# A change to a kernel

A Trainium2 kernel in Tile. Each change is traced through the code before it is run; then its result is given, and at the end why.

## The kernel

This version passes the check below.

~~~python
from contextlib import ExitStack
import concourse.bass as bass
import concourse.tile as tile
from concourse import mybir
from concourse.masks import make_identity
from concourse._compat import with_exitstack
FP = mybir.dt.float32
I32 = mybir.dt.int32
AF = mybir.ActivationFunctionType
ALU = mybir.AluOpType
AX = mybir.AxisListType
PSUM = bass.MemoryType.PSUM
DRAM = bass.MemoryType.DRAM
EPS = 1e-5
@with_exitstack
def kernel_body(
    ctx: ExitStack,
    tc: tile.TileContext,
    x: bass.AP,
    src: bass.AP,
    dst: bass.AP,
    weight: bass.AP,
    attn_l: bass.AP,
    attn_r: bass.AP,
    router_w: bass.AP,
    w1: bass.AP,
    b1: bass.AP,
    w2: bass.AP,
    b2: bass.AP,
    out: bass.AP,
):
    nc = tc.nc
    N, D = x.shape
    H, OC = attn_l.shape
    NE, _, F = w1.shape
    P = 125
    NT = N // P
    GT = 10
    NG = NT // GT
    BLOCKS = [(0, 4), (4, 3), (7, 3)]
    DC = D // 128
    FC = F // 128
    HD = H * OC
    assert N == P * NT and NT == NG * GT and HD == D and NE == 8
    const = ctx.enter_context(tc.tile_pool(name="const", bufs=1))
    big = ctx.enter_context(tc.tile_pool(name="big", bufs=2))
    work = ctx.enter_context(tc.tile_pool(name="work", bufs=3))
    small = ctx.enter_context(tc.tile_pool(name="small", bufs=2))
    ps_t = ctx.enter_context(tc.tile_pool(name="ps_t", bufs=2, space=PSUM))
    ps_h = ctx.enter_context(tc.tile_pool(name="ps_h", bufs=3, space=PSUM))
    ps_y = ctx.enter_context(tc.tile_pool(name="ps_y", bufs=3, space=PSUM))
    dram = ctx.enter_context(tc.tile_pool(name="dram", bufs=1, space=DRAM))
    x_v = x.rearrange("(p t) d -> p t d", p=P)
    out_v = out.rearrange("(p t) d -> p t d", p=P)
    xs = []
    for g in range(NG):
        xg_t = const.tile([P, GT, D], FP, name=f"x{g}")
        xs.append(xg_t)
    w_sb = const.tile([128, DC, HD + 2 * H], FP, name="w_sb")
    att = const.tile([128, 2, HD], FP, name="att")
    rows = const.tile([2 * NE, D], FP, name="rows")
    b2_sb = const.tile([NE, D], FP, name="b2_sb")
    src_sb = const.tile([P, NT], I32, name="src_sb")
    dst_sb = const.tile([P, NT], I32, name="dst_sb")
    w1_sb = [const.tile([128, DC, F], FP, name=f"w1_{e}") for e in range(NE)]
    w2_sb = [const.tile([128, FC, D], FP, name=f"w2_{e}") for e in range(NE)]
    nc.sync.dma_start(xs[0], x_v[:, 0:GT, :])
    nc.scalar.dma_start(w_sb[:, :, :HD], weight.rearrange("(c p) f -> p c f", p=128))
    for k, a in enumerate((attn_r, attn_l)):
        nc.scalar.dma_start(
            att[:, k, :], bass.AP(tensor=a.tensor, offset=a.offset, ap=[[0, 128], [1, HD]])
        )
    for g in range(1, NG):
        nc.sync.dma_start(xs[g], x_v[:, g * GT : (g + 1) * GT, :])
    nc.scalar.dma_start(dst_sb, dst[0:N].rearrange("(p t) -> p t", t=NT))
    nc.scalar.dma_start(src_sb, src[0:N].rearrange("(p t) -> p t", t=NT))
    nc.scalar.dma_start(rows[0:NE, :], router_w)
    nc.scalar.dma_start(rows[NE : 2 * NE, :], b1)
    nc.scalar.dma_start(b2_sb, b2)
    for e in range(NE):
        nc.sync.dma_start(w1_sb[e], w1[e].rearrange("(c p) f -> p c f", p=128))
        nc.sync.dma_start(w2_sb[e], w2[e].rearrange("(c p) f -> p c f", p=128))
    ident = const.tile([128, 128], FP, name="ident")
    make_identity(nc, ident)
    eps_c = const.tile([P, 1], FP, name="eps_c")
    nc.vector.memset(eps_c, EPS)
    order = const.tile([P, GT, NE], FP, name="order")
    nc.gpsimd.iota(
        order, pattern=[[0, GT], [-1, NE]], base=NE, channel_multiplier=0,
        allow_small_or_imprecise_dtypes=True,
    )
    for c in range(DC):
        wa = work.tile([128, 2, HD], FP, name="wa")
        nc.vector.tensor_mul(
            wa, att, w_sb[:, c, :HD].rearrange("p (k f) -> p k f", k=1).to_broadcast([128, 2, HD])
        )
        nc.vector.tensor_reduce(
            w_sb[:, c, HD:],
            wa.rearrange("p k (h d) -> p (k h) d", d=OC),
            AX.X,
            ALU.add,
        )
    rT = const.tile([128, DC, 2 * NE], FP, name="rT")
    def load_rows():
        for c in range(DC):
            pr = ps_t.tile([128, 2 * NE], FP, name="pr", tag="t")
            nc.tensor.transpose(
                pr, rows[:, c * 128 : (c + 1) * 128], ident[: 2 * NE, : 2 * NE]
            )
            nc.vector.tensor_copy(rT[:, c, :], pr)
    xt_tab = dram.tile([N, HD + H], FP, name="xt_tab")
    al_tab = dram.tile([N, H], FP, name="al_tab")
    al_sb = const.tile([P, NT, H], FP, name="al_sb")
    def layernorm(dest, of):
        stats = small.tile([P, GT, 6], FP, name="stats")
        mv = small.tile([P, GT, 2], FP, name="mv")
        for i in range(GT):
            nc.vector.bn_stats(stats[:, i, :], of[:, i, :])
        for i in range(GT):
            nc.vector.bn_aggr(mv[:, i, :], stats[:, i, :])
        std = small.tile([P, GT], FP, name="std")
        nc.scalar.activation(std, mv[:, :, 1], AF.Sqrt, bias=eps_c)
        rstd = small.tile([P, GT], FP, name="rstd")
        nc.vector.reciprocal(rstd, std)
        for i in range(GT):
            nc.vector.tensor_scalar(
                dest[:, i, :], of[:, i, :], mv[:, i, 0:1], rstd[:, i : i + 1],
                ALU.subtract, ALU.mult,
            )
    def transposed(rows_of, copies):
        tT = big.tile([128, DC, GT * P], FP, name="tT")
        for b0, n in BLOCKS:
            for c in range(DC):
                pt = ps_t.tile([128, n * P], FP, name="pt", tag="t")
                for i in range(n):
                    nc.tensor.transpose(
                        pt[:, i * P : (i + 1) * P],
                        rows_of[:, b0 + i, c * 128 : (c + 1) * 128],
                        ident[:P, :P],
                    )
                copies(tT[:, c, b0 * P : (b0 + n) * P], pt)
        return tT
    xt_v = xt_tab.rearrange("(p t) d -> p t d", p=P)
    for g in range(NG):
        xn = big.tile([P, GT, D], FP, name="xn", tag="tok")
        layernorm(xn, xs[g])
        xnT = transposed(xn, nc.scalar.copy)
        st = big.tile([P, GT, HD + H], FP, name="st", tag="feat")
        for i in range(GT):
            px = ps_y.tile([P, HD + 2 * H], FP, name="px", tag="y")
            for c in range(DC):
                nc.tensor.matmul(
                    px, xnT[:, c, i * P : (i + 1) * P], w_sb[:, c, :],
                    start=(c == 0), stop=(c == DC - 1),
                )
            nc.scalar.copy(st[:, i, :], px[:, : HD + H])
            nc.vector.tensor_copy(al_sb[:, g * GT + i, :], px[:, HD + H :])
        nc.sync.dma_start(xt_v[:, g * GT : (g + 1) * GT, :], st)
    nc.sync.dma_start(al_tab.rearrange("(p t) h -> p t h", p=P), al_sb)
    load_rows()
    def softmax(dest, of, n):
        m = small.tile([P, GT], FP, name="sm_m")
        nc.vector.tensor_reduce(m, of, AX.X, ALU.max)
        d = small.tile([P, GT, n], FP, name=f"sm_d{n}")
        nc.vector.tensor_tensor(d, of, wide(m, n), ALU.subtract)
        ex = small.tile([P, GT, n], FP, name=f"sm_e{n}")
        nc.scalar.activation(ex, d, AF.Exp)
        s = small.tile([P, GT], FP, name="sm_s")
        nc.vector.tensor_reduce(s, ex, AX.X, ALU.add)
        r = small.tile([P, GT], FP, name="sm_r")
        nc.vector.reciprocal(r, s)
        nc.vector.tensor_tensor(dest, ex, wide(r, n), ALU.mult)
    def wide(v, n):
        return v.rearrange("p (t k) -> p t k", k=1).to_broadcast([P, GT, n])
    gathered, prepared = {}, {}
    def gather(g):
        xg = big.tile([P, GT, HD + H], FP, name="xg", tag="feat")
        ag = small.tile([P, GT, H], FP, name="ag")
        for i in range(GT):
            t = g * GT + i
            nc.gpsimd.indirect_dma_start(
                out=ag[:, i, :], out_offset=None, in_=al_tab[:, :],
                in_offset=bass.IndirectOffsetOnAxis(ap=src_sb[:, t : t + 1], axis=0),
            )
            nc.gpsimd.indirect_dma_start(
                out=xg[:, i, :], out_offset=None, in_=xt_tab[:, :],
                in_offset=bass.IndirectOffsetOnAxis(ap=dst_sb[:, t : t + 1], axis=0),
            )
        gathered[g] = xg, ag
    def attend(g):
        xg, ag = gathered.pop(g)
        z = small.tile([P, GT, H], FP, name="z")
        nc.vector.tensor_tensor(z, ag, xg[:, :, HD:], ALU.add)
        lr = small.tile([P, GT, H], FP, name="lr")
        nc.vector.scalar_tensor_tensor(lr, z, 0.01, z, op0=ALU.mult, op1=ALU.max)
        alpha = small.tile([P, GT, H], FP, name="alpha")
        softmax(alpha, lr, H)
        prod = big.tile([P, GT, D], FP, name="prod", bufs=1)
        for i in range(GT):
            nc.vector.tensor_tensor(
                prod[:, i, :].rearrange("p (h d) -> p h d", d=OC),
                xg[:, i, :HD].rearrange("p (h d) -> p h d", d=OC),
                alpha[:, i, :].rearrange("p (h d) -> p h d", d=1).to_broadcast([P, H, OC]),
                ALU.mult,
            )
        tmp = small.tile([P, GT, OC], FP, name="tmp")
        for i in range(GT):
            nc.vector.tensor_reduce(
                tmp[:, i, :], prod[:, i, :].rearrange("p (h d) -> p d h", d=OC), AX.X, ALU.add
            )
        for i in range(GT):
            xv = xs[g][:, i, :].rearrange("p (h d) -> p h d", d=OC)
            nc.vector.tensor_tensor(
                xv, xv,
                tmp[:, i, :].rearrange("p (h d) -> p h d", h=1).to_broadcast([P, H, OC]),
                ALU.add,
            )
    def route(g):
        tok = big.tile([P, GT, D], FP, name="tok", tag="tok")
        layernorm(tok, xs[g])
        tT = transposed(tok, nc.vector.tensor_copy)
        pl = ps_t.tile([P, GT, NE], FP, name="pl", tag="t")
        for i in range(GT):
            for c in range(DC):
                nc.tensor.matmul(
                    pl[:, i, :], tT[:, c, i * P : (i + 1) * P], rT[:, c, :NE],
                    start=(c == 0), stop=(c == DC - 1),
                )
        logits = small.tile([P, GT, NE], FP, name="logits")
        nc.vector.tensor_copy(logits, pl)
        p = small.tile([P, GT, NE], FP, name="probs")
        softmax(p, logits, NE)
        def first_of_largest(v, k):
            m = small.tile([P, GT], FP, name=f"top{k}")
            nc.vector.tensor_reduce(m, v, AX.X, ALU.max)
            eq = small.tile([P, GT, NE], FP, name=f"eq{k}")
            nc.vector.tensor_tensor(eq, v, wide(m, NE), ALU.is_equal)
            nc.vector.tensor_tensor(eq, eq, order, ALU.mult)
            f = small.tile([P, GT], FP, name=f"first{k}")
            nc.vector.tensor_reduce(f, eq, AX.X, ALU.max)
            oh = small.tile([P, GT, NE], FP, name=f"oh{k}")
            nc.vector.tensor_tensor(oh, order, wide(f, NE), ALU.is_equal)
            return m, oh
        m1, oh1 = first_of_largest(p, 1)
        rest = small.tile([P, GT, NE], FP, name="rest")
        nc.vector.scalar_tensor_tensor(rest, oh1, -2.0, p, op0=ALU.mult, op1=ALU.add)
        m2, oh2 = first_of_largest(rest, 2)
        den = small.tile([P, GT], FP, name="den")
        nc.vector.tensor_tensor(den, m1, m2, ALU.add)
        nc.vector.tensor_scalar(den, den, 1e-12, None, ALU.max)
        rden = small.tile([P, GT], FP, name="rden")
        nc.vector.reciprocal(rden, den)
        comb = small.tile([P, GT, NE], FP, name="comb")
        nc.vector.tensor_tensor(comb, oh1, oh2, ALU.add)
        nc.vector.tensor_tensor(comb, comb, p, ALU.mult)
        nc.vector.tensor_tensor(comb, comb, wide(rden, NE), ALU.mult)
        prepared[g] = tok, tT, comb
    def begin_sum(g):
        tok, tT, comb = prepared[g]
        for b0, n in BLOCKS:
            pc = ps_t.tile([NE, n * P], FP, name="pc", tag="t")
            for i in range(n):
                nc.tensor.transpose(
                    pc[:, i * P : (i + 1) * P], comb[:, b0 + i, :], ident[:P, :P]
                )
            cT = small.tile([NE, n * P], FP, name="cT", bufs=2)
            nc.vector.tensor_copy(cT, pc)
            for i in range(n):
                xv = xs[g][:, b0 + i, :]
                nc.vector.tensor_add(xv, xv, tok[:, b0 + i, :])
                pb = ps_y.tile([P, D], FP, name="pb", tag="y")
                nc.tensor.matmul(
                    pb, cT[:, i * P : (i + 1) * P], b2_sb, start=True, stop=True
                )
                nc.vector.tensor_add(xv, xv, pb)
    def hidden(g, blk, e):
        tT = prepared[g][1]
        b0, n = BLOCKS[blk]
        hT = work.tile([128, FC, n * P], FP, name="hT")
        for f in range(FC):
            ph = ps_h.tile([128, n * P], FP, name="ph", tag="h")
            for c in range(DC):
                nc.tensor.matmul(
                    ph, w1_sb[e][:, c, f * 128 : (f + 1) * 128],
                    tT[:, c, b0 * P : (b0 + n) * P],
                    start=(c == 0), stop=(c == DC - 1),
                )
            nc.scalar.activation(hT[:, f, :], ph, AF.Gelu, bias=rT[:, f, NE + e : NE + e + 1])
        return hT
    def project(g, blk, e, hT):
        comb = prepared[g][2]
        b0, n = BLOCKS[blk]
        for i in range(n):
            py = ps_y.tile([P, D], FP, name="py", tag="y")
            for f in range(FC):
                nc.tensor.matmul(
                    py, hT[:, f, i * P : (i + 1) * P], w2_sb[e][:, f, :],
                    start=(f == 0), stop=(f == FC - 1),
                )
            xv = xs[g][:, b0 + i, :]
            nc.vector.scalar_tensor_tensor(
                xv, py, comb[:, b0 + i, e : e + 1], xv, op0=ALU.mult, op1=ALU.add
            )
        if e == NE - 1:
            t0 = g * GT + b0
            nc.sync.dma_start(out_v[:, t0 : t0 + n, :], xs[g][:, b0 : b0 + n, :])
    gather(0)
    gather(1)
    attend(0)
    route(0)
    begin_sum(0)
    waiting = None
    for g in range(NG):
        for blk in range(len(BLOCKS)):
            for e in range(NE):
                hT = hidden(g, blk, e)
                if waiting is not None:
                    project(*waiting)
                waiting = g, blk, e, hT
                if g + 1 < NG:
                    if (blk, e) == (0, 1):
                        attend(g + 1)
                        if g + 2 < NG:
                            gather(g + 2)
                    if (blk, e) == (1, 1):
                        route(g + 1)
                    if (blk, e) == (2, 1):
                        begin_sum(g + 1)
    project(*waiting)
_INS = [
    "x", "src", "dst", "L0_gnn_weight", "L0_gnn_attn_l", "L0_gnn_attn_r", "L0_ffn_router_w",
    "L0_ffn_w1", "L0_ffn_b1", "L0_ffn_w2", "L0_ffn_b2",
]
_OUTS = [((6250, 256), "float32")]
def kernel(**inputs):
    import numpy as _np
    import concourse.bacc as _bacc
    import concourse.tile as _tile
    from concourse import mybir as _mybir
    from concourse.bass_utils import run_bass_kernel_spmd as _run
    nc = _bacc.Bacc("TRN2", target_bir_lowering=False, num_devices=1)
    arrays, args = {}, []
    for name in _INS:
        a = _np.ascontiguousarray(inputs[name])
        arrays[f"in_{name}_dram"] = a
        args.append(nc.dram_tensor(f"in_{name}_dram", a.shape, _mybir.dt.from_np(a.dtype), kind="ExternalInput").ap())
    for i, (shape, dtype) in enumerate(_OUTS):
        dt = _mybir.dt.from_np(_np.dtype(dtype))
        args.append(nc.dram_tensor(f"out_{i}_dram", shape, dt, kind="ExternalOutput").ap())
    with _tile.TileContext(nc) as tc:
        kernel_body(tc, *args)
    r = _run(nc, [arrays], core_ids=[0])
    got = tuple(r.results[0][f"out_{i}_dram"] for i in range(len(_OUTS)))
    return got[0]
~~~

## The check

Each version is built for the chip and then run in the instruction-level simulator with its race detector on. The run must end, and the outputs must be finite and agree with the reference within bounds. A version can fail by a data race, a semaphore race, a deadlock, NaN or inf, wrong values, a read of memory that it has not written, or a refusal by the build. The simulator fills memory that was never written with NaN and refuses most reads of bytes that still belong to an earlier tile. Tile gives a tile its slot at its first write; tiles of one tag take their slots in the order in which the code first writes them, while other ready work may be reordered; a deadlock over slots is found when the kernel is built. The race detector takes semaphore waits and drains, with what follows from them, as order. Queue order serves between TensorE's matmuls and transposes, except in the row-tile case below; on another engine it does not order a compute instruction's write after an earlier compute instruction's read, whatever the distance. It also counts as data races, when nothing orders them, two engines on one PSUM bank and 32-partition quadrant, reads included; two matmuls from different row tiles of one tiling mode into one bank and quadrant; and two Pool instructions in which different Q7 cores both read or both write the same 16 partitions, the cores being counted from each operand's start partition. A wait on an engine's compute instruction covers its earlier compute instructions. Most reads of SBUF or PSUM bytes last written under another tensor's name are refused, padding included.

## Change 1, to the kernel above

~~~diff
--- before.py
+++ after.py
@@ -4,6 +4,7 @@
 from concourse import mybir
 from concourse.masks import make_identity
 from concourse._compat import with_exitstack
+from concourse.ap import dram_disjoint_views
 FP = mybir.dt.float32
 I32 = mybir.dt.int32
 AF = mybir.ActivationFunctionType
@@ -39,47 +40,44 @@
     NG = NT // GT
     BLOCKS = [(0, 4), (4, 3), (7, 3)]
     DC = D // 128
-    FC = F // 128
     HD = H * OC
-    assert N == P * NT and NT == NG * GT and HD == D and NE == 8
+    NPAIR = NE * (NE - 1) // 2
+    TS = 128
+    NS = (N + NPAIR * (TS - 1)) // TS
+    R = D + 8
+    SCALE, SHIFT, CA, CB, ID = range(D, D + 5)
+    NOBODY = 1 << 20
+    assert N == P * NT and NT == NG * GT and HD == D and F == D and NE == 8 and NS <= P
     const = ctx.enter_context(tc.tile_pool(name="const", bufs=1))
     big = ctx.enter_context(tc.tile_pool(name="big", bufs=2))
     work = ctx.enter_context(tc.tile_pool(name="work", bufs=3))
     small = ctx.enter_context(tc.tile_pool(name="small", bufs=2))
-    ps_t = ctx.enter_context(tc.tile_pool(name="ps_t", bufs=2, space=PSUM))
-    ps_h = ctx.enter_context(tc.tile_pool(name="ps_h", bufs=3, space=PSUM))
-    ps_y = ctx.enter_context(tc.tile_pool(name="ps_y", bufs=3, space=PSUM))
+    ps = ctx.enter_context(tc.tile_pool(name="ps", bufs=2, space=PSUM))
     dram = ctx.enter_context(tc.tile_pool(name="dram", bufs=1, space=DRAM))
     x_v = x.rearrange("(p t) d -> p t d", p=P)
-    out_v = out.rearrange("(p t) d -> p t d", p=P)
     xs = []
     for g in range(NG):
-        xg_t = const.tile([P, GT, D], FP, name=f"x{g}")
+        xg_t = const.tile([P, GT, R], FP, name=f"x{g}")
         xs.append(xg_t)
     w_sb = const.tile([128, DC, HD + 2 * H], FP, name="w_sb")
-    att = const.tile([128, 2, HD], FP, name="att")
-    rows = const.tile([2 * NE, D], FP, name="rows")
-    b2_sb = const.tile([NE, D], FP, name="b2_sb")
+    att = work.tile([128, 2, HD], FP, name="att", bufs=1)
+    rows = const.tile([NE, D], FP, name="rows")
     src_sb = const.tile([P, NT], I32, name="src_sb")
     dst_sb = const.tile([P, NT], I32, name="dst_sb")
-    w1_sb = [const.tile([128, DC, F], FP, name=f"w1_{e}") for e in range(NE)]
-    w2_sb = [const.tile([128, FC, D], FP, name=f"w2_{e}") for e in range(NE)]
-    nc.sync.dma_start(xs[0], x_v[:, 0:GT, :])
+    we = const.tile([128, 4, NE * D], FP, name="we")
+    w_0 = big.tile([128, NE * D], FP, name="w_0", tag="feat")
+    b2_all = const.tile([128, NE * D], FP, name="b2_all")
+    nc.sync.dma_start(xs[0][:, :, :D], x_v[:, 0:GT, :])
     nc.scalar.dma_start(w_sb[:, :, :HD], weight.rearrange("(c p) f -> p c f", p=128))
     for k, a in enumerate((attn_r, attn_l)):
         nc.scalar.dma_start(
             att[:, k, :], bass.AP(tensor=a.tensor, offset=a.offset, ap=[[0, 128], [1, HD]])
         )
     for g in range(1, NG):
-        nc.sync.dma_start(xs[g], x_v[:, g * GT : (g + 1) * GT, :])
+        nc.sync.dma_start(xs[g][:, :, :D], x_v[:, g * GT : (g + 1) * GT, :])
     nc.scalar.dma_start(dst_sb, dst[0:N].rearrange("(p t) -> p t", t=NT))
     nc.scalar.dma_start(src_sb, src[0:N].rearrange("(p t) -> p t", t=NT))
-    nc.scalar.dma_start(rows[0:NE, :], router_w)
-    nc.scalar.dma_start(rows[NE : 2 * NE, :], b1)
-    nc.scalar.dma_start(b2_sb, b2)
-    for e in range(NE):
-        nc.sync.dma_start(w1_sb[e], w1[e].rearrange("(c p) f -> p c f", p=128))
-        nc.sync.dma_start(w2_sb[e], w2[e].rearrange("(c p) f -> p c f", p=128))
+    nc.scalar.dma_start(rows, router_w)
     ident = const.tile([128, 128], FP, name="ident")
     make_identity(nc, ident)
     eps_c = const.tile([P, 1], FP, name="eps_c")
@@ -89,8 +87,71 @@
         order, pattern=[[0, GT], [-1, NE]], base=NE, channel_multiplier=0,
         allow_small_or_imprecise_dtypes=True,
     )
+    pairs = const.tile([P, GT, NPAIR], FP, name="pairs")
+    nc.gpsimd.iota(
+        pairs, pattern=[[0, GT], [1, NPAIR]], base=0, channel_multiplier=0,
+        allow_small_or_imprecise_dtypes=True,
+    )
+    begins = const.tile([NS, 2, NPAIR], FP, name="begins")
+    for u in range(2, NE + 1):
+        i = (u - 1) * (u - 2) // 2
+        nc.gpsimd.memset(begins[:, 0, i : i + u - 1], float((NE - u) * D))
+        nc.gpsimd.iota(
+            begins[:, 1, i : i + u - 1], pattern=[[-D, u - 1]], base=(NE - 1) * D,
+            channel_multiplier=0, allow_small_or_imprecise_dtypes=True,
+        )
+    number = const.tile([NS, 1], FP, name="number")
+    nc.gpsimd.iota(
+        number, pattern=[[0, 1]], base=0, channel_multiplier=1,
+        allow_small_or_imprecise_dtypes=True,
+    )
+    ones_128 = const.tile([128, 128], FP, name="ones")
+    nc.gpsimd.memset(ones_128, 1.0)
+    ones = ones_128[:P, :P]
+    before = const.tile([P, P], FP, name="before")
+    nc.gpsimd.affine_select(
+        before, ones, pattern=[[1, P]], compare_op=ALU.is_gt, fill=0.0, base=0,
+        channel_multiplier=-1,
+    )
+    for g in range(NG):
+        nc.gpsimd.iota(
+            xs[g][:, :, ID : ID + 1].bitcast(I32), pattern=[[1, GT], [1, 1]], base=g * GT,
+            channel_multiplier=NT,
+        )
+    table = dram.tile([NS * TS, R], FP, name="table")
+    empty = const.tile([128, R], FP, name="empty")
+    nc.gpsimd.memset(empty, 0.0)
+    nc.gpsimd.memset(empty[:, ID : ID + 1].bitcast(I32), NOBODY)
+    nc.sync.dma_start(
+        table.rearrange("(p s) r -> p s r", p=128),
+        empty.rearrange("p (s r) -> p s r", s=1).to_broadcast([128, NS, R]),
+    )
+    for k in range(2):
+        nc.sync.dma_start(
+            we[:, 2 + k, :].rearrange("p (e f) -> p e f", f=D),
+            w2[:, k * 128 : (k + 1) * 128, :].rearrange("e p f -> p e f"),
+        )
+    nc.sync.dma_start(
+        we[:, 0, :].rearrange("p (e f) -> p e f", f=F),
+        w1[:, 1:129, :].rearrange("e p f -> p e f"),
+    )
+    for p0, p1 in ((0, 112), (112, 127)):
+        nc.sync.dma_start(
+            we[p0:p1, 1, :].rearrange("p (e f) -> p e f", f=F),
+            w1[:, 129 + p0 : 129 + p1, :].rearrange("e p f -> p e f"),
+        )
+    nc.scalar.dma_start(
+        w_0.rearrange("p (e f) -> p e f", f=F),
+        bass.AP(tensor=w1.tensor, offset=w1.offset, ap=[[0, 128], [D * F, NE], [1, F]]),
+    )
+    nc.scalar.dma_start(
+        b2_all, bass.AP(tensor=b2.tensor, offset=b2.offset, ap=[[0, 128], [1, NE * D]])
+    )
+    for k, n in ((0, 128), (1, 127)):
+        nc.gpsimd.tensor_tensor(we[:n, k, :], we[:n, k, :], w_0[:n, :], ALU.subtract)
+    nc.sync.dma_start(we[127:128, 1, :], b1.rearrange("(o e) f -> o (e f)", o=1))
     for c in range(DC):
-        wa = work.tile([128, 2, HD], FP, name="wa")
+        wa = work.tile([128, 2, HD], FP, name="wa", bufs=1)
         nc.vector.tensor_mul(
             wa, att, w_sb[:, c, :HD].rearrange("p (k f) -> p k f", k=1).to_broadcast([128, 2, HD])
         )
@@ -100,38 +161,43 @@
             AX.X,
             ALU.add,
         )
-    rT = const.tile([128, DC, 2 * NE], FP, name="rT")
+    pm = ps.tile([128, HD + 2 * H], FP, name="pm", tag="y")
+    for c in range(DC):
+        nc.tensor.matmul(pm, ones_128, w_sb[:, c, :], start=(c == 0), stop=(c == DC - 1))
+    for c in range(DC):
+        nc.vector.scalar_tensor_tensor(
+            w_sb[:, c, :], pm, -1.0 / D, w_sb[:, c, :], op0=ALU.mult, op1=ALU.add
+        )
+    rT = const.tile([128, DC, NE], FP, name="rT")
     def load_rows():
+        mean = const.tile([NE, 1], FP, name="mean")
+        nc.vector.tensor_reduce(mean, rows, AX.X, ALU.add)
+        nc.vector.tensor_scalar(mean, mean, 1.0 / D, None, ALU.mult)
+        nc.vector.tensor_scalar(rows, rows, mean, None, ALU.subtract)
         for c in range(DC):
-            pr = ps_t.tile([128, 2 * NE], FP, name="pr", tag="t")
-            nc.tensor.transpose(
-                pr, rows[:, c * 128 : (c + 1) * 128], ident[: 2 * NE, : 2 * NE]
-            )
+            pr = ps.tile([128, NE], FP, name="pr", tag="t")
+            nc.tensor.transpose(pr, rows[:, c * 128 : (c + 1) * 128], ident[:NE, :NE])
             nc.vector.tensor_copy(rT[:, c, :], pr)
     xt_tab = dram.tile([N, HD + H], FP, name="xt_tab")
     al_tab = dram.tile([N, H], FP, name="al_tab")
     al_sb = const.tile([P, NT, H], FP, name="al_sb")
-    def layernorm(dest, of):
+    def statistics(of):
         stats = small.tile([P, GT, 6], FP, name="stats")
         mv = small.tile([P, GT, 2], FP, name="mv")
         for i in range(GT):
-            nc.vector.bn_stats(stats[:, i, :], of[:, i, :])
+            nc.vector.bn_stats(stats[:, i, :], of[:, i, :D])
         for i in range(GT):
             nc.vector.bn_aggr(mv[:, i, :], stats[:, i, :])
         std = small.tile([P, GT], FP, name="std")
         nc.scalar.activation(std, mv[:, :, 1], AF.Sqrt, bias=eps_c)
         rstd = small.tile([P, GT], FP, name="rstd")
         nc.vector.reciprocal(rstd, std)
-        for i in range(GT):
-            nc.vector.tensor_scalar(
-                dest[:, i, :], of[:, i, :], mv[:, i, 0:1], rstd[:, i : i + 1],
-                ALU.subtract, ALU.mult,
-            )
+        return mv, rstd
     def transposed(rows_of, copies):
         tT = big.tile([128, DC, GT * P], FP, name="tT")
         for b0, n in BLOCKS:
             for c in range(DC):
-                pt = ps_t.tile([128, n * P], FP, name="pt", tag="t")
+                pt = ps.tile([128, n * P], FP, name="pt", tag="t")
                 for i in range(n):
                     nc.tensor.transpose(
                         pt[:, i * P : (i + 1) * P],
@@ -142,37 +208,38 @@
         return tT
     xt_v = xt_tab.rearrange("(p t) d -> p t d", p=P)
     for g in range(NG):
-        xn = big.tile([P, GT, D], FP, name="xn", tag="tok")
-        layernorm(xn, xs[g])
-        xnT = transposed(xn, nc.scalar.copy)
+        _, rstd = statistics(xs[g])
+        xT = transposed(xs[g], nc.scalar.copy)
         st = big.tile([P, GT, HD + H], FP, name="st", tag="feat")
         for i in range(GT):
-            px = ps_y.tile([P, HD + 2 * H], FP, name="px", tag="y")
+            px = ps.tile([P, HD + 2 * H], FP, name="px", tag="y")
             for c in range(DC):
                 nc.tensor.matmul(
-                    px, xnT[:, c, i * P : (i + 1) * P], w_sb[:, c, :],
+                    px, xT[:, c, i * P : (i + 1) * P], w_sb[:, c, :],
                     start=(c == 0), stop=(c == DC - 1),
                 )
-            nc.scalar.copy(st[:, i, :], px[:, : HD + H])
-            nc.vector.tensor_copy(al_sb[:, g * GT + i, :], px[:, HD + H :])
+            nc.scalar.activation(
+                st[:, i, :], px[:, : HD + H], AF.Copy, scale=rstd[:, i : i + 1]
+            )
+            nc.vector.tensor_scalar(
+                al_sb[:, g * GT + i, :], px[:, HD + H :], rstd[:, i : i + 1], None, ALU.mult
+            )
         nc.sync.dma_start(xt_v[:, g * GT : (g + 1) * GT, :], st)
     nc.sync.dma_start(al_tab.rearrange("(p t) h -> p t h", p=P), al_sb)
     load_rows()
-    def softmax(dest, of, n):
+    def wide(v, n):
+        return v.rearrange("p (t k) -> p t k", k=1).to_broadcast([v.shape[0], v.shape[1], n])
+    def long(v):
+        return v.rearrange("p (t k) -> p t k", t=1).to_broadcast([v.shape[0], GT, v.shape[1]])
+    def exponents(of, n):
         m = small.tile([P, GT], FP, name="sm_m")
         nc.vector.tensor_reduce(m, of, AX.X, ALU.max)
         d = small.tile([P, GT, n], FP, name=f"sm_d{n}")
         nc.vector.tensor_tensor(d, of, wide(m, n), ALU.subtract)
         ex = small.tile([P, GT, n], FP, name=f"sm_e{n}")
         nc.scalar.activation(ex, d, AF.Exp)
-        s = small.tile([P, GT], FP, name="sm_s")
-        nc.vector.tensor_reduce(s, ex, AX.X, ALU.add)
-        r = small.tile([P, GT], FP, name="sm_r")
-        nc.vector.reciprocal(r, s)
-        nc.vector.tensor_tensor(dest, ex, wide(r, n), ALU.mult)
-    def wide(v, n):
-        return v.rearrange("p (t k) -> p t k", k=1).to_broadcast([P, GT, n])
-    gathered, prepared = {}, {}
+        return d, ex
+    gathered = {}
     def gather(g):
         xg = big.tile([P, GT, HD + H], FP, name="xg", tag="feat")
         ag = small.tile([P, GT, H], FP, name="ag")
@@ -193,8 +260,13 @@
         nc.vector.tensor_tensor(z, ag, xg[:, :, HD:], ALU.add)
         lr = small.tile([P, GT, H], FP, name="lr")
         nc.vector.scalar_tensor_tensor(lr, z, 0.01, z, op0=ALU.mult, op1=ALU.max)
+        _, ex = exponents(lr, H)
+        s = small.tile([P, GT], FP, name="sm_s")
+        nc.vector.tensor_reduce(s, ex, AX.X, ALU.add)
+        r = small.tile([P, GT], FP, name="sm_r")
+        nc.vector.reciprocal(r, s)
         alpha = small.tile([P, GT, H], FP, name="alpha")
-        softmax(alpha, lr, H)
+        nc.vector.tensor_tensor(alpha, ex, wide(r, H), ALU.mult)
         prod = big.tile([P, GT, D], FP, name="prod", bufs=1)
         for i in range(GT):
             nc.vector.tensor_tensor(
@@ -209,124 +281,247 @@
                 tmp[:, i, :], prod[:, i, :].rearrange("p (h d) -> p d h", d=OC), AX.X, ALU.add
             )
         for i in range(GT):
-            xv = xs[g][:, i, :].rearrange("p (h d) -> p h d", d=OC)
+            xv = xs[g][:, i, :D].rearrange("p (h d) -> p h d", d=OC)
             nc.vector.tensor_tensor(
                 xv, xv,
                 tmp[:, i, :].rearrange("p (h d) -> p h d", h=1).to_broadcast([P, H, OC]),
                 ALU.add,
             )
+    count = const.tile([P, NPAIR], FP, name="count0")
+    nc.vector.memset(count, 0.0)
+    held = const.tile([P, NPAIR], FP, name="held0")
+    nc.vector.memset(held, 0.0)
+    shift = const.tile([P, NPAIR], FP, name="shift0")
+    nc.vector.memset(shift, 0.0)
+    given = const.tile([P, 1], FP, name="given0")
+    nc.vector.memset(given, 0.0)
+    owner = const.tile([NS, NPAIR], FP, name="owner")
+    nc.vector.memset(owner, 0.0)
+    places = dram_disjoint_views(table, NT)
+    def tiny(name):
+        return small.tile([P, GT], FP, name=name)
     def route(g):
-        tok = big.tile([P, GT, D], FP, name="tok", tag="tok")
-        layernorm(tok, xs[g])
-        tT = transposed(tok, nc.vector.tensor_copy)
-        pl = ps_t.tile([P, GT, NE], FP, name="pl", tag="t")
+        x1 = xs[g]
+        mv, rstd = statistics(x1)
+        nc.vector.tensor_copy(x1[:, :, SCALE], rstd)
+        nc.vector.scalar_tensor_tensor(
+            x1[:, :, SHIFT], mv[:, :, 0], -1.0, rstd, op0=ALU.mult, op1=ALU.mult
+        )
+        tT = transposed(x1, nc.scalar.copy)
+        pl = ps.tile([P, GT, NE], FP, name="pl", tag="r")
         for i in range(GT):
             for c in range(DC):
                 nc.tensor.matmul(
-                    pl[:, i, :], tT[:, c, i * P : (i + 1) * P], rT[:, c, :NE],
+                    pl[:, i, :], tT[:, c, i * P : (i + 1) * P], rT[:, c, :],
                     start=(c == 0), stop=(c == DC - 1),
                 )
         logits = small.tile([P, GT, NE], FP, name="logits")
-        nc.vector.tensor_copy(logits, pl)
-        p = small.tile([P, GT, NE], FP, name="probs")
-        softmax(p, logits, NE)
-        def first_of_largest(v, k):
-            m = small.tile([P, GT], FP, name=f"top{k}")
-            nc.vector.tensor_reduce(m, v, AX.X, ALU.max)
-            eq = small.tile([P, GT, NE], FP, name=f"eq{k}")
-            nc.vector.tensor_tensor(eq, v, wide(m, NE), ALU.is_equal)
-            nc.vector.tensor_tensor(eq, eq, order, ALU.mult)
-            f = small.tile([P, GT], FP, name=f"first{k}")
-            nc.vector.tensor_reduce(f, eq, AX.X, ALU.max)
-            oh = small.tile([P, GT, NE], FP, name=f"oh{k}")
-            nc.vector.tensor_tensor(oh, order, wide(f, NE), ALU.is_equal)
-            return m, oh
-        m1, oh1 = first_of_largest(p, 1)
+        nc.vector.tensor_tensor(logits, pl, wide(rstd, NE), ALU.mult)
+        d, ex = exponents(logits, NE)
+        eq1 = small.tile([P, GT, NE], FP, name="eq1")
+        nc.vector.scalar_tensor_tensor(eq1, d, 0.0, order, op0=ALU.is_equal, op1=ALU.mult)
+        f1 = tiny("f1")
+        nc.vector.tensor_reduce(f1, eq1, AX.X, ALU.max)
+        oh1 = small.tile([P, GT, NE], FP, name="oh1")
+        nc.vector.tensor_tensor(oh1, order, wide(f1, NE), ALU.is_equal)
         rest = small.tile([P, GT, NE], FP, name="rest")
-        nc.vector.scalar_tensor_tensor(rest, oh1, -2.0, p, op0=ALU.mult, op1=ALU.add)
-        m2, oh2 = first_of_largest(rest, 2)
-        den = small.tile([P, GT], FP, name="den")
-        nc.vector.tensor_tensor(den, m1, m2, ALU.add)
-        nc.vector.tensor_scalar(den, den, 1e-12, None, ALU.max)
-        rden = small.tile([P, GT], FP, name="rden")
-        nc.vector.reciprocal(rden, den)
-        comb = small.tile([P, GT, NE], FP, name="comb")
-        nc.vector.tensor_tensor(comb, oh1, oh2, ALU.add)
-        nc.vector.tensor_tensor(comb, comb, p, ALU.mult)
-        nc.vector.tensor_tensor(comb, comb, wide(rden, NE), ALU.mult)
-        prepared[g] = tok, tT, comb
-    def begin_sum(g):
-        tok, tT, comb = prepared[g]
-        for b0, n in BLOCKS:
-            pc = ps_t.tile([NE, n * P], FP, name="pc", tag="t")
+        nc.vector.scalar_tensor_tensor(rest, oh1, -2.0, ex, op0=ALU.mult, op1=ALU.add)
+        m2 = tiny("m2")
+        nc.vector.tensor_reduce(m2, rest, AX.X, ALU.max)
+        eq2 = small.tile([P, GT, NE], FP, name="eq2")
+        nc.vector.tensor_tensor(eq2, rest, wide(m2, NE), ALU.is_equal)
+        nc.vector.tensor_tensor(eq2, eq2, order, ALU.mult)
+        f2 = tiny("f2")
+        nc.vector.tensor_reduce(f2, eq2, AX.X, ALU.max)
+        s1 = tiny("s1")
+        nc.vector.tensor_scalar(s1, m2, 1.0, None, ALU.add)
+        nc.vector.reciprocal(s1, s1)
+        s2 = tiny("s2")
+        nc.vector.tensor_tensor(s2, m2, s1, ALU.mult)
+        first = tiny("first")
+        nc.vector.tensor_tensor(first, f1, f2, ALU.is_gt)
+        a1 = tiny("a1")
+        nc.vector.tensor_tensor(a1, first, s1, ALU.mult)
+        a2 = tiny("a2")
+        nc.vector.scalar_tensor_tensor(a2, first, 0.0, s2, op0=ALU.is_equal, op1=ALU.mult)
+        nc.vector.tensor_tensor(x1[:, :, CA], a1, a2, ALU.add)
+        nc.vector.tensor_tensor(a1, first, s2, ALU.mult)
+        nc.vector.scalar_tensor_tensor(a2, first, 0.0, s1, op0=ALU.is_equal, op1=ALU.mult)
+        nc.vector.tensor_tensor(x1[:, :, CB], a1, a2, ALU.add)
+        u = tiny("u")
+        nc.vector.tensor_tensor(u, f1, f2, ALU.max)
+        v = tiny("v")
+        nc.vector.tensor_tensor(v, f1, f2, ALU.min)
+        nc.vector.tensor_scalar(u, u, -1.5, None, ALU.add)
+        w = tiny("w")
+        nc.vector.scalar_tensor_tensor(w, u, 0.5, u, op0=ALU.mult, op1=ALU.mult)
+        pair = tiny("pair")
+        nc.vector.scalar_tensor_tensor(pair, w, -1.125, v, op0=ALU.add, op1=ALU.add)
+        mine = small.tile([P, GT, NPAIR], FP, name="mine")
+        nc.vector.tensor_tensor(mine, pairs, wide(pair, NPAIR), ALU.is_equal)
+        return mine
+    def place(g, mine):
+        nonlocal count, held, shift, given
+        ahead = small.tile([P, NPAIR], FP, name="ahead")
+        nc.vector.tensor_tensor(ahead, count, shift, ALU.add)
+        rank = ps.tile([P, GT, NPAIR], FP, name="rank", tag="h")
+        nc.tensor.matmul(rank, before, mine, start=True, stop=False)
+        nc.tensor.matmul(rank, ident[:P, :P], long(ahead), start=False, stop=False)
+        for i in range(GT - 1):
+            n = GT - 1 - i
+            nc.tensor.matmul(
+                rank[:, i + 1 :, :], ones,
+                mine[:, i : i + 1, :].to_broadcast([P, n, NPAIR]),
+                start=False, stop=(i == GT - 2),
+            )
+        total = small.tile([P, NPAIR], FP, name="total")
+        nc.vector.tensor_reduce(total, mine.rearrange("p t k -> p k t"), AX.X, ALU.add)
+        pc = ps.tile([P, NPAIR], FP, name="pc", tag="r")
+        nc.tensor.matmul(pc, ones, total, start=True, stop=False)
+        nc.tensor.matmul(pc, ident[:P, :P], count, start=False, stop=True)
+        count = const.tile([P, NPAIR], FP, name=f"count{g + 1}")
+        nc.vector.tensor_copy(count, pc)
+        slices = small.tile([P, NPAIR], I32, name="slices")
+        nc.vector.tensor_scalar(slices, pc, float(TS - 1), None, ALU.add)
+        nc.vector.tensor_scalar(
+            slices, slices, TS.bit_length() - 1, None, ALU.logical_shift_right
+        )
+        was = held
+        held = const.tile([P, NPAIR], FP, name=f"held{g + 1}")
+        nc.vector.tensor_copy(held, slices)
+        more = small.tile([P, NPAIR], FP, name="more")
+        nc.vector.tensor_tensor(more, held, was, ALU.subtract)
+        ends = small.tile([P, NPAIR], FP, name="ends")
+        nc.vector.tensor_tensor_scan(
+            ends, more, more, given, op0=ALU.add, op1=ALU.bypass
+        )
+        given = const.tile([P, 1], FP, name=f"given{g + 1}")
+        nc.vector.tensor_copy(given, ends[:, NPAIR - 1 :])
+        starts = small.tile([P, NPAIR], FP, name="starts")
+        nc.vector.tensor_tensor(starts, ends, more, ALU.subtract)
+        jump = small.tile([P, NPAIR], FP, name="jump")
+        nc.vector.tensor_tensor(jump, starts, was, ALU.subtract)
+        nc.vector.scalar_tensor_tensor(
+            jump, jump, float(TS), shift, op0=ALU.mult, op1=ALU.subtract
+        )
+        limit = small.tile([P, NPAIR], FP, name="limit")
+        nc.vector.scalar_tensor_tensor(
+            limit, was, float(TS), shift, op0=ALU.mult, op1=ALU.add
+        )
+        at = small.tile([P, GT, NPAIR], FP, name="at")
+        nc.vector.tensor_tensor(at, rank, long(limit), ALU.is_ge)
+        nc.vector.tensor_tensor(at, at, long(jump), ALU.mult)
+        nc.vector.tensor_tensor(at, at, rank, ALU.add)
+        nc.vector.tensor_tensor(at, at, mine, ALU.mult)
+        row = tiny("row")
+        nc.vector.tensor_reduce(row, at, AX.X, ALU.add)
+        row_i = small.tile([P, GT], I32, name="row_i")
+        nc.vector.tensor_copy(row_i, row)
+        for i in range(GT):
+            nc.gpsimd.indirect_dma_start(
+                out=places[g * GT + i][:, :],
+                out_offset=bass.IndirectOffsetOnAxis(ap=row_i[:, i : i + 1], axis=0),
+                in_=xs[g][:, i, :], in_offset=None,
+            )
+        new = small.tile([P, NPAIR], FP, name="new")
+        nc.vector.tensor_scalar(new, more, 0.0, None, ALU.is_gt)
+        nc.vector.tensor_tensor(new, new, jump, ALU.mult)
+        was_shift = shift
+        shift = const.tile([P, NPAIR], FP, name=f"shift{g + 1}")
+        nc.vector.tensor_tensor(shift, was_shift, new, ALU.add)
+        began = small.tile([NS, NPAIR], FP, name="began")
+        nc.vector.tensor_scalar(began, starts[:NS, :], number, None, ALU.is_le)
+        nc.vector.scalar_tensor_tensor(
+            began, ends[:NS, :], number, began, op0=ALU.is_gt, op1=ALU.mult
+        )
+        nc.vector.tensor_tensor(owner, owner, began, ALU.add)
+    gather(0)
+    gather(1)
+    for g in range(NG):
+        attend(g)
+        if g + 2 < NG:
+            gather(g + 2)
+        place(g, route(g))
+    where = const.tile([NS, 2], FP, name="where")
+    for k in range(2):
+        name_it = small.tile([NS, NPAIR], FP, name="name_it")
+        nc.vector.tensor_tensor(name_it, owner, begins[:, k, :], ALU.mult)
+        nc.vector.tensor_reduce(where[:, k : k + 1], name_it, AX.X, ALU.add)
+    pw = ps.tile([1, 2, NS], FP, name="pw", tag="r")
+    for k in range(2):
+        nc.tensor.transpose(pw[:, k, :], where[:, k : k + 1], ident[:NS, :NS])
+    experts = const.tile([1, NS, 2], I32, name="experts")
+    nc.vector.tensor_copy(experts.rearrange("o s k -> o k s"), pw)
+    NTOK = 3
+    toks = []
+    for i in range(NTOK):
+        t = const.tile([128, D + 1], FP, name=f"tok{i}")
+        nc.vector.memset(t[:, D:], 1.0)
+        toks.append(t)
+    ends_at = dram_disjoint_views(out, NS)
+    LOADS = 4
+    expert_at = {}
+    for j in range(NS):
+        if j % LOADS == 0:
+            n = min(LOADS, NS - j)
+            _, vals = nc.values_load_multi_w_load_instructions(
+                experts[0:1, j : j + n, :].rearrange("o s k -> o (s k)"),
+                engines=[mybir.EngineType.PE, mybir.EngineType.DVE],
+                min_val=0, max_val=(NE - 1) * D,
+                skip_runtime_bounds_check_because="sums of at most one entry of `begins`",
+            )
             for i in range(n):
-                nc.tensor.transpose(
-                    pc[:, i * P : (i + 1) * P], comb[:, b0 + i, :], ident[:P, :P]
-                )
-            cT = small.tile([NE, n * P], FP, name="cT", bufs=2)
-            nc.vector.tensor_copy(cT, pc)
-            for i in range(n):
-                xv = xs[g][:, b0 + i, :]
-                nc.vector.tensor_add(xv, xv, tok[:, b0 + i, :])
-                pb = ps_y.tile([P, D], FP, name="pb", tag="y")
-                nc.tensor.matmul(
-                    pb, cT[:, i * P : (i + 1) * P], b2_sb, start=True, stop=True
-                )
-                nc.vector.tensor_add(xv, xv, pb)
-    def hidden(g, blk, e):
-        tT = prepared[g][1]
-        b0, n = BLOCKS[blk]
-        hT = work.tile([128, FC, n * P], FP, name="hT")
-        for f in range(FC):
-            ph = ps_h.tile([128, n * P], FP, name="ph", tag="h")
+                expert_at[j + i] = vals[2 * i : 2 * i + 2]
+        at = expert_at.pop(j)
+        xr = work.tile([128, R], FP, name="xr", bufs=5)
+        nc.sync.dma_start(xr, table[j * TS : (j + 1) * TS, :])
+        tok = toks[j % NTOK]
+        nc.scalar.activation(
+            tok[:, :D], xr[:, :D], AF.Identity,
+            bias=xr[:, SHIFT : SHIFT + 1], scale=xr[:, SCALE : SCALE + 1],
+        )
+        pt = ps.tile([128, DC, 128], FP, name="pt2", tag="t")
+        for c in range(DC):
+            nc.tensor.transpose(pt[:, c, :], tok[:, 1 + c * 128 : 129 + c * 128], ident)
+        tokT = work.tile([128, DC, 128], FP, name="tokT")
+        nc.vector.tensor_copy(tokT, pt)
+        ph = ps.tile([128, 2 * F], FP, name="ph", tag="h")
+        for k in range(2):
             for c in range(DC):
                 nc.tensor.matmul(
-                    ph, w1_sb[e][:, c, f * 128 : (f + 1) * 128],
-                    tT[:, c, b0 * P : (b0 + n) * P],
+                    ph[:, k * F : (k + 1) * F], tokT[:, c, :], we[:, c, bass.ds(at[k], F)],
                     start=(c == 0), stop=(c == DC - 1),
                 )
-            nc.scalar.activation(hT[:, f, :], ph, AF.Gelu, bias=rT[:, f, NE + e : NE + e + 1])
-        return hT
-    def project(g, blk, e, hT):
-        comb = prepared[g][2]
-        b0, n = BLOCKS[blk]
-        for i in range(n):
-            py = ps_y.tile([P, D], FP, name="py", tag="y")
-            for f in range(FC):
+        hid = work.tile([128, 2 * F], FP, name="hid")
+        nc.scalar.activation(hid, ph, AF.Gelu)
+        pg = ps.tile([128, 4, 128], FP, name="pg", tag="r")
+        for c in range(4):
+            nc.tensor.transpose(pg[:, c, :], hid[:, c * 128 : (c + 1) * 128], ident)
+        hidT = work.tile([128, 4, 128], FP, name="hidT")
+        nc.scalar.copy(hidT, pg)
+        py = ps.tile([128, 2, D], FP, name="py", tag="y")
+        for k in range(2):
+            for c in range(2):
                 nc.tensor.matmul(
-                    py, hT[:, f, i * P : (i + 1) * P], w2_sb[e][:, f, :],
-                    start=(f == 0), stop=(f == FC - 1),
+                    py[:, k, :], hidT[:, 2 * k + c, :], we[:, 2 + c, bass.ds(at[k], D)],
+                    start=(c == 0), stop=(c == 1),
                 )
-            xv = xs[g][:, b0 + i, :]
+        acc = work.tile([128, D], FP, name="acc", bufs=4)
+        nc.vector.tensor_tensor(acc, xr[:, :D], tok[:, :D], ALU.add)
+        for k, col in ((0, CA), (1, CB)):
             nc.vector.scalar_tensor_tensor(
-                xv, py, comb[:, b0 + i, e : e + 1], xv, op0=ALU.mult, op1=ALU.add
-            )
-        if e == NE - 1:
-            t0 = g * GT + b0
-            nc.sync.dma_start(out_v[:, t0 : t0 + n, :], xs[g][:, b0 : b0 + n, :])
-    gather(0)
-    gather(1)
-    attend(0)
-    route(0)
-    begin_sum(0)
-    waiting = None
-    for g in range(NG):
-        for blk in range(len(BLOCKS)):
-            for e in range(NE):
-                hT = hidden(g, blk, e)
-                if waiting is not None:
-                    project(*waiting)
-                waiting = g, blk, e, hT
-                if g + 1 < NG:
-                    if (blk, e) == (0, 1):
-                        attend(g + 1)
-                        if g + 2 < NG:
-                            gather(g + 2)
-                    if (blk, e) == (1, 1):
-                        route(g + 1)
-                    if (blk, e) == (2, 1):
-                        begin_sum(g + 1)
-    project(*waiting)
+                acc, b2_all[:, bass.ds(at[k], D)], xr[:, col : col + 1], acc,
+                op0=ALU.mult, op1=ALU.add,
+            )
+        for k, col in ((0, CA), (1, CB)):
+            nc.vector.scalar_tensor_tensor(
+                acc, py[:, k, :], xr[:, col : col + 1], acc, op0=ALU.mult, op1=ALU.add
+            )
+        nc.gpsimd.indirect_dma_start(
+            out=ends_at[j][:, :],
+            out_offset=bass.IndirectOffsetOnAxis(ap=xr[:, ID : ID + 1].bitcast(I32), axis=0),
+            in_=acc, in_offset=None, bounds_check=N - 1, oob_is_err=False,
+        )
 _INS = [
     "x", "src", "dst", "L0_gnn_weight", "L0_gnn_attn_l", "L0_gnn_attn_r", "L0_ffn_router_w",
     "L0_ffn_w1", "L0_ffn_b1", "L0_ffn_w2", "L0_ffn_b2",
~~~

### Trace

1. Hunks in order.
- Import of `dram_disjoint_views`.
- Constants: NPAIR=28, TS=128, NS=(6250+28·127)//128=76, R=264, columns SCALE..ID=256..260. One PSUM pool `ps`, bufs=2, tags t, y, r, h. `xs` widens to R. New `we`, `w_0` (tag feat), `b2_all`.
- Setup: iotas, `begins`, `before`, ID column, DRAM `table` filled from `empty`, weight loads, `we -= w_0`, b1 into partition 127.
- `w_sb` and `rows` mean-centred; layernorm becomes `statistics` plus scaling.
- `route` writes SCALE, SHIFT, CA, CB; `place` ranks tokens and scatters `xs` rows to `table`.
- Final loop over 76 slices: register-indexed experts, scatter to `out`.

2. PSUM banks. Tag t: `pt` 500 fp32, `pt2` 256. Tag y: `pm`/`px` 256+2H, `py` 512. Tag r: `pl` 80, `pc` 28, `pw` 152, `pg` 512. Tag h: `rank` 280, `ph` 512. Each fits 2 KiB; 4 tags × 2 = 8 banks, exactly the 8 available.

3. SBUF per partition. `xs` 5×10560=52800, `we` 32768, `b2_all` 8192, other const about 11 KB. big: tT 2×10000, feat about 2×10600, prod 10240. work about 31 KB, small about 22 KB. Total near 200 KiB against roughly 208 KiB usable. H is not printed, so the byte total cannot be formed exactly; the margin is about 8 KiB.

4. Slots of tag feat: `w_0`, five `st`, then `xg`. `w_0` is released after the two gpsimd subtractions, which need only DMAs. `xg(g+2)` waits on `attend(g)`, issued before it. The chain `count`, `held`, `shift`, `given` uses distinct names, so no slot is reused. `sm_m` is released within `exponents`. No cycle forms.

5. Who writes each column of `xs[g]` before the scatter `in_=xs[g][:, i, :]`? That read covers all R=264 columns.
- 0..255: `nc.sync.dma_start(xs[g][:, :, :D], ...)`, updated in `attend`.
- 256: `tensor_copy(x1[:, :, SCALE], rstd)`.
- 257: `x1[:, :, SHIFT]`.
- 258, 259: `x1[:, :, CA]`, `x1[:, :, CB]`.
- 260: the iota into `xs[g][:, :, ID : ID + 1]`.
- 261..263: `range(D, D + 5)` names five columns while `R = D + 8`. No memset or DMA of `xs[g]` covers them; `memset(empty, 0.0)` writes `empty` only.
`xs[g]` sit in const, first tenants of their bytes, so those bytes are never-written memory, not an earlier tile's. In `place(0, ...)` at i=0, the indirect DMA reads 125 partitions × columns 261..263 unwritten. This happens on every schedule and for all 50 scatters.

6. What follows from that read? The simulator fills never-written memory with NaN, so 3 of 264 elements per row are NaN. They go to `table`, and back through `nc.sync.dma_start(xr, table[...])`. Compute reads `xr[:, :D]` and columns 256..260 only; `out` receives `acc`, so the NaN would not reach the output. The check nonetheless names a read of memory not written as a failure, and this DMA reads such bytes. It is met at the first scatter, either as an unwritten read or as NaN on the way.

7. Does anything fail earlier, in setup? `we[:,0]` holds w1 rows 1..128, `we[0:127,1]` rows 129..255, partition 127 gets b1. The subtraction reads `we[:127,1]` and `w_0[:127]`, both written, both starting at partition 0, so each Q7 core keeps its own partitions. `begins` covers i..i+u-2 for u=2..8: 0, 1–2, 3–5, 6–9, 10–14, 15–20, 21–27, all 28 columns. `empty` and `ones_128` are fully written before use. NOBODY as int bits is a finite subnormal in fp32 view. These close.

8. Algebra. Since tok sums to zero, tok0 = −Σ others, so Σ_{d≥1} tok_d(w1_d − w1_0) equals tok·w1; `tok[:, 1+c*128 : 129+c*128]` reaches column 256, the memset 1.0, which meets b1 in partition 127. Centring `w_sb` with `pm` (column sums on all partitions, ×−1/D) makes x·W' = (x−mean)·W; rstd scaling finishes the norm. Pair index: 0.5(u−1.5)²−1.125+v = (u−1)(u−2)/2+v−1; u=2,v=1 gives 0, u=8,v=7 gives 27. `begins[0]`=(8−u)·D matches CA (larger order value). `begins[1]` = 7D − D(v−1) = (8−v)D. Consistent.

9. PSUM accumulation. `rank`: first matmul `start=True` writes all 280 columns, later ones add on set bits. `ph` and `py`: group k=1 starts after group k=0 ends; the Trainium skill page "PSUM — Partial Sum Buffer" states that a first matmul clears bits, not data, so k=0's result survives. `st` on ScalarE and `al_sb` on VectorE both read `px`; Tile serialises two engines on one bank within a tile. `pc` is read by VectorE only.

10. Slot bookkeeping. A pair with `was` slices has its last slice ending at row `was*128+shift`=limit; ranks at or over it jump to `starts*128`. Counts only grow, so leftover room lies in the last slice alone. Total slices ≤ Σ ceil(count/128) ≤ 76. Rows stay unique, so the disjoint views of `table` hide no overlap. Unowned slices give expert 0 and ID=NOBODY, dropped by `bounds_check=N - 1, oob_is_err=False`.

11. Builder matters. The code of `dram_disjoint_views` is not printed, so its ordering against the `table` fill and later reads is not traced. Operand legality of the integer shift, `tensor_tensor_scan`, the broadcast moving operands and the register slices `bass.ds(at[k], ...)` is open: the Trainium skill does not say. The register-indexed operand of the matmul is the moving one, `we`, and stays within 8·256 columns since at ≤ 7·256. A build refusal is possible but no printed line shows one.

12. Weighing. The certain fault is step 5: the first scatter in `place(0)` reads columns 261..263 of `xs[0]`, which no instruction writes, on every schedule. A build refusal (steps 3, 11) would come earlier but is only possible. NaN reported on the way is the second form the same read could take, and a pass needs the copy of these padding bytes to go unchecked. Forecast: a read of unwritten memory at the first scatter.

Verdict before the run: it reads memory that it has not written, or goes out of bounds (chance of passing: 20 in 100).

### Result

The version read memory that it had not written, or went out of bounds.

~~~text
RuntimeError: Attempt to read data for sbuf tensor x0_72 (id: 6) accessed memory that's partially uninitialized
~~~

## Trying a fix

Step 5 found this fault: tensor `x0` in the message is `xs[0]`, whose columns 261 to 263 the scatter's `in_=xs[g][:, i, :]` reads unwritten. A repair can write the padding of every `xs[g]`; the loop that sets `ID` reaches all five and keeps `R`.

~~~diff
--- before.py
+++ after.py
@@ -119,4 +119,5 @@
             channel_multiplier=NT,
         )
+        nc.gpsimd.memset(xs[g][:, :, ID + 1 :], 0.0)
     table = dram.tile([NS * TS, R], FP, name="table")
     empty = const.tile([128, R], FP, name="empty")
~~~

With the memset, columns 0 to 263 of each `xs[g]` are written before the scatter, so the read finds no unwritten bytes. No tile grows. The memset shares no column with the iota or the loads, and both Pool writes start at partition 0. What remains is what the first stop hid: the ordering of `places` against the fill and reads of `table`, the register slices and the final scatter. A pass is likelier than not. Chance of passing: 77 in 100.

The patched version passed the check.

The run confirms that writing columns 261 to 263 ends the refusal and that no second fault which the check can find was hidden behind it; the patched version was not run on a chip. The patch gives the padding a writer and keeps the whole change. It alters no output value, because nothing that computes an output reads those columns, so what it ends is only the refusal by the check. Another place to mend was `R = D + 8`: with `D + 5` there would be no padding to write.

## Why change 1 failed

The deciding rule comes from the check: most reads of unwritten bytes are refused, even when a DMA merely copies them. Before the change, `xs[g]` was `D` wide and its load filled it whole. By the code only the checker objects: the padding passes through `table` into `xr`, and neither compute nor the final scatter reads it there. On a chip: not run.

The trace in hindsight. Step 5 decided it and holds, its counts of 125 partitions and 50 scatters included. Step 3's arithmetic is false, though it did not decide the result: its own terms add up to about 209,000 bytes, or 204 KiB, which leaves under 4 KiB of the 208 rather than about 8, and its other const tiles come to more than 13 KB by their printed shapes, not 11, and its work tiles to 28,832 bytes, not about 31 KB. Step 6 left open an unwritten read or NaN; the message settles it as the unwritten read. Step 11 is wrong to call the Trainium skill silent on all the items it lists: the page "VectorE: DVE Perf Modes" states that the compiler back end refuses a `tensor_tensor_scan` whose SBUF inputs start in different partitions, and here `more` and `given` both start at partition 0. Step 3's total was an estimate, H not being printed, and step 11 left open the unprinted `dram_disjoint_views` and the builder's behaviour. The runs do not give the total, but they answer both points as far as the check goes: the patched version keeps those lines and passed, so the space, the shift, the scan and the register slices are accepted by the build and the simulator.

To carry over. When a change pads a tile's row to carry extra columns and any instruction or DMA then reads the whole row, list the writer of every column up to the padded width, since the simulator refuses most reads of unwritten padding even if nothing later uses it.
